# A change to a kernel

A Trainium2 kernel in Tile for eight cores. Each change is traced through the code before it is run; then its result is given, and at the end why.

## The inputs

From the reference program:

~~~python
kernel_name = 'mk_adaln_d2_jaxref_r8_508d01'
~~~

The reference program's inputs, by name, type and shape, before any split over the cores:

~~~text
L0_attn_x: bfloat16 [32, 256, 128]
L0_attn_Wq: bfloat16 [128, 128]
L0_attn_bq: bfloat16 [128]
L0_attn_Wk: bfloat16 [128, 128]
L0_attn_bk: bfloat16 [128]
L0_attn_Wv: bfloat16 [128, 128]
L0_attn_bv: bfloat16 [128]
L0_attn_Wo: bfloat16 [128, 128]
L0_attn_bo: bfloat16 [128]
L0_attn_slopes: bfloat16 [16]
L0_ffn_router_weight: bfloat16 [128, 16]
L0_ffn_gate_up_proj: bfloat16 [16, 128, 128]
L0_ffn_gate_up_proj_bias: bfloat16 [16, 128]
L0_ffn_down_proj: bfloat16 [16, 64, 128]
L0_ffn_down_proj_bias: bfloat16 [16, 128]
L0_c: bfloat16 [32, 128]
L0_wmod: bfloat16 [128, 768]
L1_attn_W_query: bfloat16 [16, 128, 8]
L1_attn_W_key: bfloat16 [16, 128, 8]
L1_attn_W_val: bfloat16 [16, 128, 8]
L1_attn_W_out: bfloat16 [16, 8, 128]
L1_ffn_router_w: bfloat16 [16, 128]
L1_ffn_Wg: bfloat16 [16, 128, 64]
L1_ffn_Wu: bfloat16 [16, 128, 64]
L1_ffn_Wd: bfloat16 [16, 64, 128]
L1_ffn_Sg: bfloat16 [128, 256]
L1_ffn_Su: bfloat16 [128, 256]
L1_ffn_Sd: bfloat16 [256, 128]
L1_ffn_shared_gate_w: bfloat16 [128, 1]
L1_c: bfloat16 [32, 128]
L1_wmod: bfloat16 [128, 768]
~~~

## The kernel

This version passes the check below.

~~~python
import functools
import math
from contextlib import ExitStack
import numpy as np
import concourse.bass as bass
from concourse import mybir
from concourse.kernels.custom_comms.operand import DstId, remote_transfer
from concourse.libnrt import (
    PhysicalAddress,
    get_dma_mask_from_physical,
    logical_to_physical_core_id,
)
AF = mybir.ActivationFunctionType
ALU = mybir.AluOpType
F32 = mybir.dt.float32
BF = mybir.dt.bfloat16
HF = mybir.dt.float16
RSQ8 = 1.0 / math.sqrt(8.0)
CORES = ("core_a", "core_b", "hbm")
PEF = 0.85
GLIM = 7.0 * 1.702 / (1.0 + math.exp(-7.0 * 1.702))
def input_shard_spec():
    return {
        "L0_attn_x": (CORES, None, None),
        "L0_c": (CORES, None),
        "L1_c": (CORES, None),
    }
@functools.cache
def _route(logical, node_parity):
    rank = logical % 8
    ps = logical_to_physical_core_id(logical, node_parity, trn_type="TRN2")
    pd = logical_to_physical_core_id(logical - rank, node_parity, trn_type="TRN2")
    return rank, PhysicalAddress.from_phys(pd), get_dma_mask_from_physical(ps, pd)
def kernel(tc, ins, outs):
    with ExitStack() as es:
        _body(tc, ins, outs[0], es)
def _body(tc, ins, out, es):
    nc = tc.nc
    V, S, G, T = nc.vector, nc.scalar, nc.gpsimd, nc.tensor
    cst = es.enter_context(tc.sbuf_pool(name="cst", bufs=1))
    wk = es.enter_context(tc.sbuf_pool(name="wk", bufs=2))
    psc = es.enter_context(tc.psum_pool(name="psc", bufs=2))
    pcp = es.enter_context(tc.psum_pool(name="pc", bufs=1))
    pfp = es.enter_context(tc.psum_pool(name="pf", bufs=3))
    drp = es.enter_context(tc.tile_pool(name="dr", bufs=2, space=bass.MemoryType.DRAM))
    def c_tile(shape, dt, name):
        return cst.tile(shape, dt, name=name)
    es.enter_context(tc.manual_schedule(engines={
        mybir.EngineType.PE, mybir.EngineType.DVE, mybir.EngineType.Pool, mybir.EngineType.Activation}))
    def load(dst, src, eng=None):
        (eng or nc.sync).dma_start(out=dst, in_=src)
    x0 = c_tile([128, 8, 128], BF, "x0")
    xr = ins["L0_attn_x"].rearrange("b (p t) d -> p b (t d)", t=2)
    arrive = {}
    def first(key, dst, src):
        load(dst, src)
        arrive[key] = 3.0 + .38 * len(arrive)
    cT = c_tile([128, 2, 4], BF, "cT")
    wm = [c_tile([128, 768], BF, f"wm{l}") for l in range(2)]
    wqkvo = c_tile([128, 4, 128], BF, "wqkvo")
    bq = c_tile([128, 1], BF, "bq")
    bcol = c_tile([128, 1], BF, "bcol")
    bo = c_tile([1, 128], BF, "bo")
    slp = c_tile([128, 16], BF, "slp")
    def first_x(b):
        first(f"x{b}", x0[:, 2 * b:2 * b + 2, :].rearrange("p t d -> p (t d)"), xr[:, b])
    first("c0", cT[:, 0], ins["L0_c"].rearrange("b d -> d b"))
    first_x(0)
    first("Wq", wqkvo[:, 0, :], ins["L0_attn_Wq"][:, :])
    first("wm0", wm[0][:], ins["L0_wmod"][:, :])
    first("Wk", wqkvo[:, 1, :], ins["L0_attn_Wk"][:, :])
    first("bq", bq[:], ins["L0_attn_bq"][:].unsqueeze(1))
    first("Wv", wqkvo[:, 2, :], ins["L0_attn_Wv"][:, :])
    first("slp", slp[:], ins["L0_attn_slopes"][:].partition_broadcast(128))
    first_x(1)
    first_x(2)
    first("Wo", wqkvo[:, 3, :], ins["L0_attn_Wo"][:, :])
    first("bv", bcol[:], ins["L0_attn_bv"][:].unsqueeze(1))
    first("bo", bo[:], ins["L0_attn_bo"][:].unsqueeze(0))
    first_x(3)
    first("c1", cT[:, 1], ins["L1_c"].rearrange("b d -> d b"))
    first("wm1", wm[1][:], ins["L1_wmod"][:, :])
    rwb = [c_tile([128, 16], BF, "rwb0"), c_tile([128, 1], BF, "rwb1")]
    rw = [c_tile([128, 16], F32, "rw0"), c_tile([128, 17], F32, "rw1")]
    load(rwb[0][:], ins["L0_ffn_router_weight"][:, :])
    gu0 = c_tile([128, 16, 128], BF, "gu0")
    load(gu0[:], ins["L0_ffn_gate_up_proj"].rearrange("e d f -> d e f"))
    gbr = c_tile([128, 16, 64], BF, "gbr")
    ubr = c_tile([128, 16, 64], BF, "ubr")
    gub = ins["L0_ffn_gate_up_proj_bias"].rearrange("e (f t) -> t (e f)", t=2)
    wd = [c_tile([128, 8, 128], BF, "wd0"), c_tile([128, 10, 128], BF, "wd1")]
    load(wd[0][:], ins["L0_ffn_down_proj"].rearrange("(c e) f d -> (e f) c d", e=2))
    db = c_tile([128, 128], BF, "db")
    w1 = c_tile([128, 3, 16, 8], BF, "w1")
    for i, n in enumerate(("query", "key", "val")):
        load(w1[:, i], ins["L1_attn_W_" + n].rearrange("h d k -> d h k"))
    w1o = c_tile([128, 128], BF, "w1o")
    load(w1o[:], ins["L1_attn_W_out"].rearrange("h v e -> (h v) e"))
    rw1r = c_tile([16, 128], BF, "rw1r")
    load(rw1r[:], ins["L1_ffn_router_w"][:, :])
    load(rwb[1][:], ins["L1_ffn_shared_gate_w"][:, :])
    wg1 = c_tile([128, 1280], BF, "wg1")
    wu1 = c_tile([128, 1280], BF, "wu1")
    for t, e, s in ((wg1, "Wg", "Sg"), (wu1, "Wu", "Su")):
        load(t[:, 0:1024].rearrange("p (e f) -> p e f", e=16), ins["L1_ffn_" + e].rearrange("e d f -> d e f"))
        load(t[:, 1024:1280], ins["L1_ffn_" + s][:, :])
    load(wd[1][:, 0:8], ins["L1_ffn_Wd"].rearrange("(c e) f d -> (e f) c d", e=2))
    load(wd[1][:, 8:10], ins["L1_ffn_Sd"].rearrange("(c p) d -> p c d", p=128))
    identf = c_tile([128, 128], F32, "identf")
    identh = c_tile([128, 128], HF, "identh")
    identb = c_tile([128, 128], BF, "identb")
    mhalf = c_tile([128, 1], F32, "mhalf")
    hmask = c_tile([128, 4], F32, "hmask")
    kpi = c_tile([128, 2], mybir.dt.int32, "kpi")
    ones2 = c_tile([128, 256], BF, "ones2")
    kp = c_tile([128, 2], F32, "kp")
    vx = [[c_tile([128, 2, 16, 10], BF if l == 0 else HF, f"vx{l}{b}") for b in range(4)] for l in range(2)]
    ev = [c_tile([128, 7, 256 * n], BF, f"ev{k}") for k, n in enumerate((2, 1, 1))]
    ev2 = [c_tile([128, 7, 256 * n], BF, f"ew{k}") for k, n in enumerate((2, 1, 1))]
    x1 = [c_tile([128, 8, 128], F32, f"x1_{l}") for l in range(2)]
    x2 = [c_tile([128, 8, 128], F32, "x2"), c_tile([128, 8, 128], BF, "y")]
    xin = [x0, x2[0]]
    now = [0.0]
    free = {"V": 0.0, "G": 0.0, "T": 0.0, "S": 0.0}
    psum_free = [0.0, 0.0, 0.0]
    ready_list = []
    LAT = 0.1
    class Task:
        def __init__(self, fn, eng, cost, deps=(), prio=0, al=False, fr=False, gcost=0.0, lat=0.0):
            self.fn, self.eng, self.cost, self.deps, self.prio = fn, eng, cost * (PEF if eng == "T" else 1.0), [x for x in deps if x is not None], prio
            self.al, self.fr, self.gcost, self.lat, self.end = al, fr, gcost, lat, None
            ready_list.append(self)
        def ok(self):
            t = now[0]
            for x in self.deps:
                if x.end is None or x.end + (x.lat if x.eng == self.eng else max(x.lat, LAT)) > t + 1e-9:
                    return False
            return not self.al or min(psum_free) <= t
        def emit(self, eng=None):
            eng = eng or self.eng
            cost = self.gcost if (self.eng in "XN" and eng == "G") else self.cost
            if self.al:
                psum_free[psum_free.index(min(psum_free))] = 1e9
            self.fn(eng) if self.eng in "XN" else self.fn()
            self.end = max(now[0], free[eng]) + cost
            free[eng] = self.end
            if self.fr:
                psum_free[psum_free.index(1e9)] = self.end + LAT
            if self in ready_list:
                ready_list.remove(self)
    def pick(eng):
        if free[eng] > now[0] + 1e-9:
            return
        own = [x for x in ready_list if (x.eng == eng or (eng == "V" and x.eng == "N")) and x.ok()]
        if own:
            return min(own, key=lambda x: x.prio).emit(eng)
        if eng in "VG":
            both = [x for x in ready_list if x.eng == "X" and x.ok()]
            if eng == "G":
                ahead = [x.prio for x in ready_list if x.eng in "VN" and x.ok()]
                both += [x for x in ready_list if x.eng == "N" and x.ok() and sum(p < x.prio for p in ahead) >= 3]
            if both:
                min(both, key=lambda x: x.prio).emit(eng)
    def engine(e):
        return V if e == "V" else G
    def ln_tasks(src, t0, l, k, dst, dep, prio):
        box = {}
        def stats():
            sv = wk.tile([128, 2, 6], F32, name="st", bufs=4)
            mv = box["mv"] = wk.tile([128, 2, 2], F32, name="mv", bufs=4)
            for t in range(2):
                V.bn_stats(sv[:, t, :], src[:, t0 + t, :])
            for t in range(2):
                V.bn_aggr(mv[:, t, :], sv[:, t, :])
        def rstd():
            rs = box["rs"] = wk.tile([128, 2], F32, name="rs", bufs=4)
            G.tensor_scalar(rs[:], box["mv"][:, :, 1], 1e-5, None, ALU.add)
            G.tensor_tensor(rs[:], rs[:], mhalf[:, 0:1].to_broadcast([128, 2]), ALU.pow)
        def norm(e):
            xn = box["xn"] = wk.tile([128, 2, 128], F32 if k else HF, name=f"xn{k}", bufs=3)
            for t in range(2):
                engine(e).tensor_scalar(xn[:, t, :], src[:, t0 + t, :], box["mv"][:, t, 0:1], box["rs"][:, t:t + 1],
                                        ALU.subtract, ALU.mult)
        def tr():
            box["pm"] = pfp.tile([128, 2, 128], F32 if k else HF, name="m_ln", tag="f")
            for t in range(2):
                T.transpose(box["pm"][:, t, :], box["xn"][:, t, :], (identf if k else identh)[:])
        def ev_():
            bb = t0 // 2
            V.tensor_scalar(dst[:], box["pm"][:].rearrange("p t d -> p (t d)"),
                            modc[l][:, k + 1, bb:bb + 1], modc[l][:, k, bb:bb + 1], ALU.mult, ALU.add)
        x = Task(stats, "V", .7, [dep], prio)
        x = Task(rstd, "G", .95, [x, marks["idn"]], prio - .5)
        x = Task(norm, "N", .5, [x], prio, gcost=1.55)
        x = Task(tr, "T", .34 if k else .22, [x, marks["idn"]], prio, al=True)
        return Task(ev_, "V", .34, [x, marks["modc"][l]], prio, fr=True)
    qk = {}
    def pre_tasks(l, b, dep, prio):
        hT = wk.tile([128, 256], HF, name="hT1", bufs=3)
        qm = wk.tile([128, 4, 256], HF, name="qm", bufs=4)
        kT = wk.tile([128, 256], HF, name="kT", bufs=4)
        box = {}
        x = ln_tasks(xin[l], 2 * b, l, 0, hT, dep, prio)
        def qkm():
            pm = box["qk"] = pfp.tile([128, 2, 256], F32, name="m_qk", tag="f")
            T.matmul(pm[:, 0, :], lhsT=wqT[l], rhs=hT[:], start=True, stop=True)
            T.matmul(pm[:, 1, :], lhsT=wkT[l], rhs=hT[:], start=True, stop=True)
        def qke():
            q = box["q"] = wk.tile([128, 256], HF, name="q", bufs=3)
            if l == 0:
                V.tensor_scalar(q[:], box["qk"][:, 0, :], bqf[:], None, ALU.add)
            else:
                V.tensor_copy(q[:], box["qk"][:, 0, :])
        def kke():
            V.tensor_copy(kT[:], box["qk"][:, 1, :])
        def kv():
            pm = box["kv"] = pfp.tile([128, 256], F32, name="m_v", tag="f")
            for kt in range(2):
                T.matmul(pm[:, 128 * kt:128 + 128 * kt], lhsT=hT[:, 128 * kt:128 * kt + 128], rhs=wvT[l], start=True, stop=True)
        def kve():
            pm = box["kv"]
            dst = vx[l][b][:].rearrange("p k h c -> p (k h) c")[:, :, 0:8]
            src = pm[:].rearrange("p (kh d) -> p kh d", d=8)
            if l == 0 and not exact[0]:
                V.tensor_tensor(dst, src, eb[:].rearrange("p k h -> p (k h)").unsqueeze(2).to_broadcast([128, 32, 8]), ALU.mult)
            else:
                V.tensor_copy(dst, src)
        def fin(half):
            for i in (2 * half, 2 * half + 1):
                V.tensor_scalar(qm[:, i, :], box["q"][:], hmask[:, i:i + 1], None, ALU.mult)
        h = x
        x = Task(qkm, "T", .45, [x] + marks["wqk"][l], prio, al=True)
        y = Task(qke, "V", .4, [x], prio)
        y = Task(kke, "V", .34, [y], prio, fr=True)
        y = Task(lambda: fin(0), "V", .4, [y], prio)
        f1 = Task(lambda: fin(1), "V", .4, [y], prio)
        z = Task(kv, "T", .25, [h] + marks["wv"][l], prio, al=True)
        z = Task(kve, "V", .34, [z], prio, fr=True)
        qk[l, b] = (qm, kT, y, f1, z)
    ctxs = {}
    class Unit:
        def __init__(self, mm, act, mm_cost, act_cost, table, after=None):
            self.mm, self.act, self.mc, self.ac, self.table, self.after = mm, act, mm_cost * PEF, act_cost, table, after
    exact = [False]
    zs = [c_tile([128, 4, 32, 2], F32, f"zs{l}") for l in range(2)]
    zc = c_tile([128, 4, 32, 2], F32, "zc")
    zok = c_tile([128, 2], F32, "zok")
    zbf = c_tile([128, 2], BF, "zbf")
    zall = c_tile([128, 8, 2], BF, "zall")
    zmin = c_tile([128, 1], BF, "zmin")
    zint = c_tile([1, 1], mybir.dt.int32, "zint")
    kcol = c_tile([128, 2, 128], F32, "kcol")
    kci = c_tile([128, 2, 128], mybir.dt.int32, "kci")
    sl8 = c_tile([128, 16], F32, "sl8")
    def range_tasks(l):
        lo, hi = ((2.0 ** -40, 2.0 ** 60), (2.0 ** -60, 2.0 ** 100))[l]
        def rng():
            V.tensor_scalar(zc[:], zs[l][:], lo, hi, ALU.max, ALU.min)
            V.tensor_tensor(zc[:], zc[:], zs[l][:], ALU.is_equal)
            V.tensor_reduce(zok[:, l:l + 1], zc[:].rearrange("p b h c -> p (b h c)"), mybir.AxisListType.X, ALU.min)
            if l == 1:
                V.tensor_copy(zbf[:], zok[:])
        Task(rng, "V", .8, [last_cn[0]], 34.5)
    def units_e(l, b):
        qm, kT, _, _, _ = qk[l, b]
        out = []
        for u in range(8):
            i, jp = u // 2, u % 2
            box = {}
            def mm(i=i, jp=jp, box=box):
                s = box["s"] = psc.tile([128, 2, 2, 256], F32, name="s", tag="sc")
                for kt in range(2):
                    for jj in range(2):
                        j = 2 * jp + jj
                        T.matmul(s[:, jj, kt, :], lhsT=kT[32 * j:32 * j + 32, 128 * kt:128 * kt + 128],
                                 rhs=qm[32 * j:32 * j + 32, i, :], start=True, stop=True, tile_position=(32 * j, 0))
            def act(box=box):
                p = box["p"] = wk.tile([128, 2, 2, 256], BF, name="p", bufs=5)
                S.activation(p[:], box["s"][:], AF.Exp, scale=RSQ8)
            def act_exact(i=i, jp=jp, box=box):
                s = psc.tile([128, 2, 2, 256], F32, name="s", tag="sc")
                for jj in range(2):
                    j = 2 * jp + jj
                    for qt in range(2):
                        T.matmul(s[:, jj, qt, :], lhsT=qm[32 * j:32 * j + 32, i, 128 * qt:128 * qt + 128],
                                 rhs=kT[32 * j:32 * j + 32, :], start=True, stop=True, tile_position=(32 * j, 0))
                st, mx = xst, xmx
                for jj in range(2):
                    h = 4 * (2 * jp + jj) + i
                    for qt in range(2):
                        if l == 0:
                            V.scalar_tensor_tensor(st[:, jj, qt, :], kcol[:].rearrange("p t k -> p (t k)"), sl8[:, h:h + 1], s[:, jj, qt, :], ALU.mult, ALU.add)
                        else:
                            V.tensor_copy(st[:, jj, qt, :], s[:, jj, qt, :])
                V.tensor_reduce(mx[:], st.rearrange("p j q k -> p (j q) k"), mybir.AxisListType.X, ALU.max)
                V.tensor_tensor(st.rearrange("p j q k -> p (j q) k"), st.rearrange("p j q k -> p (j q) k"),
                                mx[:].unsqueeze(2).to_broadcast([128, 4, 256]), ALU.subtract)
                pq = xpq
                S.activation(pq, st, AF.Exp, scale=RSQ8)
                pt = psc.tile([128, 2, 2, 256], HF, name="s", tag="sc")
                for jj in range(2):
                    for kt in range(2):
                        for qt in range(2):
                            T.transpose(pt[:, jj, kt, 128 * qt:128 * qt + 128], pq[:, jj, qt, 128 * kt:128 * kt + 128], identh[:])
                p = box["p"] = wk.tile([128, 2, 2, 256], BF, name="p", bufs=5)
                V.tensor_copy(p[:], pt[:])
            def pv(i=i, jp=jp, box=box, u=u):
                if u == 0:
                    ctxs[l, b] = pcp.tile([128, 2, 16, 10], F32, name="ctx")
                ctx, p = ctxs[l, b], box["p"]
                for jj in range(2):
                    h = 4 * (2 * jp + jj) + i
                    for qt in range(2):
                        for kt in range(2):
                            T.matmul(ctx[:, qt, h, :], lhsT=p[:, jj, kt, 128 * qt:128 * qt + 128], rhs=vx[l][b][:, kt, h, :],
                                     start=(kt == 0), stop=(kt == 1))
            def after(exp, pv=pv, u=u):
                deps = [exp, qk[l, b][4], last_cn[0] if u == 0 else None]
                x = Task(pv, "T", .2, deps, -900)
                if u == 7:
                    chain(l, b, x)
            if exact[0]:
                mm, act = (lambda: None), act_exact
            out.append(Unit(mm, act, .43, .91, 0, after))
        return out
    last_cn = [None]
    cns = []
    def chain(l, b, pv):
        prio = PRIO[l, b]
        box = {}
        def norm():
            ctx = ctxs[l, b]
            rz = wk.tile([128, 2, 16], F32, name="rz")
            if not exact[0]:
                V.tensor_copy(zs[l][:, b], ctx[:, :, :, 8:10].rearrange("p q h c -> p (q h) c"))
            V.reciprocal(rz[:], ctx[:, :, :, 8])
            cn = box["cn"] = wk.tile([128, 2, 128], HF, name="cn")
            V.tensor_tensor(cn[:].rearrange("p q (h d) -> p (q h) d", h=16), ctx[:].rearrange("p q h c -> p (q h) c")[:, :, 0:8],
                            rz[:].rearrange("p q h -> p (q h)").unsqueeze(2).to_broadcast([128, 32, 8]), ALU.mult)
        def tr():
            box["pm"] = pfp.tile([128, 2, 128], HF, name="m_ct", tag="f")
            for qt in range(2):
                T.transpose(box["pm"][:, qt, :], box["cn"][:, qt, :], identh[:])
        def ce():
            box["cT"] = wk.tile([128, 2, 128], HF, name="cT_")
            V.tensor_copy(box["cT"][:], box["pm"][:])
        def wo():
            pm = box["pm"] = pfp.tile([128, 2, 128], F32, name="m_o", tag="f")
            for qt in range(2):
                T.matmul(pm[:, qt, :], lhsT=box["cT"][:, qt, :], rhs=wog[l][:, b, :], start=True, stop=(l == 1))
                if l == 0:
                    T.matmul(pm[:, qt, :], lhsT=ones2[:, 0:128], rhs=bob[:, b, :], start=False, stop=True)
        def res():
            V.tensor_tensor(x1[l][:, 2 * b:2 * b + 2, :], box["pm"][:], xin[l][:, 2 * b:2 * b + 2, :], ALU.add)
        x = last_cn[0] = Task(norm, "V", .75, [pv], -900)
        cns.append(x)
        if len(cns) in (4, 8) and not exact[0]:
            range_tasks(l)
        x = Task(tr, "T", .25, [x], prio, al=True)
        x = Task(ce, "V", .2, [x], prio, fr=True)
        x = Task(wo, "T", .26, [x, marks["wo", l]], prio, al=True)
        x = Task(res, "V", .34, [x], prio, fr=True)
        route_tasks(l, b, x, prio)
    ff = {}
    ydone = {}
    wqueue = []
    class Later:
        eng, lat, end = "S", 0.0, None
    def units_w(l, b):
        f = ff[l, b]
        wb = f["wb"] = wk.tile([128, 9, 256], HF, name="wb", bufs=4)
        for c0 in (0, 4, 8):
            n = min(4, 9 - c0)
            box = {}
            def mm(c0=c0, n=n, box=box):
                s = box["s"] = psc.tile([128, 4, 256], F32, name="wbp", tag="sc")
                for k in range(n):
                    T.matmul(s[:, k, :], lhsT=selw[:, c0 + k, :], rhs=wTs[b][:], start=True, stop=True)
            def act(c0=c0, n=n, box=box):
                S.copy(wb[:, c0:c0 + n, :], box["s"][:, 0:n, :])
            def after(x, c0=c0, n=n):
                for c in range(c0, c0 + n):
                    f["wk"][c].end = x.end
            wqueue.append(Unit(mm, act, n * .22, .06 + .213 * n, None, after))
    def route_tasks(l, b, dep, prio):
        nr = 16 if l == 0 else 17
        hF = wk.tile([128, 256], F32, name="hF", bufs=2)
        hT = wk.tile([128, 256], HF, name="hT2", bufs=4)
        f = ff[l, b] = dict(hT=hT)
        spread = (l, b) in SPREAD
        box = {}
        x = ln_tasks(x1[l], 2 * b, l, 2, hF, dep, prio)
        def cast(e):
            engine(e).tensor_copy(hT[:], hF[:])
        f["h"] = Task(cast, "N", .2, [x], prio, gcost=.3)
        def rmm():
            pm = box["pm"] = pfp.tile([128, 2, 17], F32, name="m_r", tag="f")
            for t in range(2):
                T.matmul(pm[:, t, 0:nr], lhsT=hF[:, 128 * t:128 * t + 128], rhs=rw[l][:], start=True, stop=True)
        def top2():
            pm = box["pm"]
            m8 = wk.tile([128, 2, 8], F32, name="m8")
            for t in range(2):
                V.max(m8[:, t, :], pm[:, t, 0:16])
            mask = box["mask"] = wk.tile([128, 2, 17], F32, name="mask", bufs=4)
            ms = wk.tile([128, 2, 1], F32, name="ms")
            V.tensor_tensor(ms[:], m8[:, :, 0:1], m8[:, :, 1:2], ALU.add)
            V.tensor_tensor(mask[:, :, 0:16], pm[:, :, 0:16], m8[:, :, 1:2].to_broadcast([128, 2, 16]), ALU.is_ge)
            d = box["d"] = wk.tile([128, 2, 17], F32, name="d")
            V.scalar_tensor_tensor(d[:, :, 0:16], ms[:].to_broadcast([128, 2, 16]), -0.5, pm[:, :, 0:16], ALU.mult, ALU.add)
            if l == 1:
                V.memset(mask[:, :, 16:17], 1.0)
                V.tensor_scalar(d[:, :, 16:17], pm[:, :, 16:17], 0.5, None, ALU.mult)
        def tanh():
            tt = box["tt"] = wk.tile([128, 2, 17], F32, name="tt")
            S.activation(tt[:, :, 0:nr], box["d"][:, :, 0:nr], AF.Tanh)
        def w2():
            w = box["w"] = wk.tile([128, 2, 17], HF, name="w2")
            V.scalar_tensor_tensor(w[:, :, 0:nr], box["tt"][:, :, 0:nr], 1.0, box["mask"][:, :, 0:nr], ALU.add, ALU.mult)
        def wtr():
            box["pm"] = pfp.tile([17, 2, 128], HF, name="m_wT", tag="f")
            for t in range(2):
                T.transpose(box["pm"][0:nr, t, :], box["w"][:, t, 0:nr], identh[:])
        def wout():
            wT = f["wT"] = wTs[b]
            V.tensor_scalar(wT[0:nr, :], box["pm"][0:nr].rearrange("p t q -> p (t q)"), 0.5, None, ALU.mult)
            if spread:
                return
            wdr = drp.tile([17, 256], HF, name="wdr", bufs=4)
            wb = f["wb"] = wk.tile([128, 9, 256], HF, name="wb", bufs=4)
            load(wdr[0:nr, :], wT[0:nr, :])
            for e in range(2):
                load(wb[64 * e:64 * e + 64, 0:8, :], wdr[e:16:2, :].partition_broadcast(64))
            if l == 1:
                load(wb[:, 8, :], wdr[16, :].partition_broadcast(128))
        x = Task(rmm, "T", .2, [x, marks["rw", l]], prio, al=True)
        x = Task(top2, "V", .7, [x], prio, fr=True)
        x = f["tanh"] = Task(tanh, "S", .2, [x], prio)
        x = Task(w2, "V", .15, [x], prio)
        x = Task(wtr, "T", .2, [x], prio, al=True)
        x = Task(wout, "V", .2, [x], prio, fr=True, lat=0.0 if spread else 6.2)
        f["wk"] = [Later() for _ in range(10)] if spread else [x] * 10
        if spread:
            f["wsrc"] = x
    def units_s(l, b):
        nch = 8 if l == 0 else 10
        f = ff[l, b]
        hT = f["hT"]
        f["sg"] = wk.tile([128, 10, 256], HF, name="sg", bufs=4)
        sg = f["sg"]
        f["sunits"] = {}
        out = []
        for c0 in range(0, nch, 4):
            n = min(4, nch - c0)
            box = {}
            def mm(c0=c0, n=n, box=box):
                s = box["s"] = psc.tile([128, 4, 256], F32, name="sgp", tag="sc")
                for k in range(n):
                    c = c0 + k
                    if l == 0:
                        wgt = gu0[:].rearrange("p e (f t) -> p e f t", t=2)[:, 2 * c:2 * c + 2, :, 0]
                        T.matmul(s[:, k, :], lhsT=wgt, rhs=hT[:], start=True, stop=False)
                        T.matmul(s[:, k, :], lhsT=gbr[:, 2 * c:2 * c + 2, :].rearrange("p e f -> p (e f)"), rhs=ones2[:, 0:256], start=False, stop=True)
                    else:
                        T.matmul(s[:, k, :], lhsT=wg1[:, 128 * c:128 * c + 128], rhs=hT[:], start=True, stop=True)
            def act(c0=c0, n=n, box=box):
                S.activation(sg[:, c0:c0 + n, :], box["s"][:, 0:n, :], AF.Silu, scale=(1.702 if l == 0 else 1.0))
            def after(x, c0=c0, n=n):
                for c in range(c0, c0 + n):
                    f["sunits"][c] = x
                if c0 + n == nch:
                    up_tasks(l, b)
            out.append(Unit(mm, act, n * .18 * (2 if l == 0 else 1), .06 + .213 * n, 18, after))
        return out
    def up_tasks(l, b):
        prio = PRIO[l, b]
        nst = 4 if l == 0 else 5
        f = ff[l, b]
        hT, sg = f["hT"], f["sg"]
        act = wk.tile([128, 10, 256], HF, name="act", bufs=3)
        us, gws, ucs, gls = {}, {}, {}, {}
        def glin(k):
            gls[k] = wk.tile([128, 2, 256], HF, name="gl", bufs=3)
            V.tensor_scalar(gls[k][:], sg[:, 2 * k:2 * k + 2, :], GLIM, 1.0 / 1.702, ALU.min, ALU.mult)
        def gate_w(k, e):
            wb = f["wb"]
            cs = slice(2 * k, 2 * k + 2)
            gws[k] = wk.tile([128, 2, 256], HF, name="gw", bufs=6)
            wbs = wb[:, cs, :] if k < 4 else wb[:, 8:9, :].to_broadcast([128, 2, 256])
            engine(e).tensor_tensor(gws[k][:], gls[k][:] if l == 0 else sg[:, cs, :], wbs, ALU.mult)
        def u_mm(k):
            u = us[k] = pfp.tile([128, 2, 256], F32, name="u", tag="f")
            for i in range(2):
                c = 2 * k + i
                if l == 0:
                    wup = gu0[:].rearrange("p e (f t) -> p e f t", t=2)[:, 2 * c:2 * c + 2, :, 1]
                    T.matmul(u[:, i, :], lhsT=wup, rhs=hT[:], start=True, stop=False)
                    T.matmul(u[:, i, :], lhsT=ubr[:, 2 * c:2 * c + 2, :].rearrange("p e f -> p (e f)"), rhs=ones2[:, 0:256], start=False, stop=True)
                else:
                    T.matmul(u[:, i, :], lhsT=wu1[:, 128 * c:128 * c + 128], rhs=hT[:], start=True, stop=True)
        def clip(k):
            ucs[k] = wk.tile([128, 2, 256], HF, name="uc", bufs=4)
            V.tensor_scalar(ucs[k][:], us[k][:], -6.0, 8.0, ALU.max, ALU.min)
        def prod(k):
            V.tensor_tensor(act[:, 2 * k:2 * k + 2, :], us[k][:] if k not in ucs else ucs[k][:], gws[k][:], ALU.mult)
        def copy(k):
            ucs[k] = wk.tile([128, 2, 256], HF, name="uc", bufs=4)
            S.copy(ucs[k][:], us[k][:])
        ps, cl = [], []
        for k in range(nst):
            su = f["sunits"][2 * k + 1]
            pk = prio + .01 * k
            fw = f["wk"][2 * k if k < 4 else 8]
            g = Task(functools.partial(glin, k), "V", .21, [fw, su, ps[k - 3] if k >= 3 else None], pk) if l == 0 else None
            g = Task(functools.partial(gate_w, k), "X", .34, [g, fw, su], pk, gcost=1.11)
            u = Task(functools.partial(u_mm, k), "T", .78 if l == 0 else .4, [fw, f["h"]] + ([ps[k - 2]] if k >= 2 else []) + ([g] if l == 1 else []), pk + .02, al=True)
            if l == 0:
                u = Task(functools.partial(clip, k), "V", .6, [u], pk, fr=True)
                ps.append(Task(functools.partial(prod, k), "V", .34, [u, g], pk))
            elif (l, b) in SPREAD and k % 2:
                u = Task(functools.partial(copy, k), "S", .5, [u], pk, fr=True)
                ps.append(Task(functools.partial(prod, k), "V", .34, [u, g], pk))
            else:
                ps.append(Task(functools.partial(prod, k), "V", .61, [u, g], pk, fr=True))
        box = {}
        nch = 2 * nst
        def down(t):
            if t == 0:
                box["pm"] = pfp.tile([128, 2, 128], F32, name="m_d", tag="f")
            pm = box["pm"]
            for c in range(nch):
                T.matmul(pm[:, t, :], lhsT=act[:, c, 128 * t:128 * t + 128], rhs=wd[l][:, c, :], start=(c == 0), stop=(l == 1 and c == nch - 1))
            if l == 0:
                T.matmul(pm[:, t, :], lhsT=f["wT"][:, 128 * t:128 * t + 128], rhs=db[:], start=False, stop=True)
        def dmul():
            tmp = box["tmp"] = wk.tile([128, 2, 128], F32, name="tmp")
            V.tensor_tensor(tmp[:], box["pm"][:], gbs[l][:, b:b + 1, :].to_broadcast([128, 2, 128]), ALU.mult)
        def dadd(e):
            engine(e).tensor_tensor(x2[l][:, 2 * b:2 * b + 2, :], box["tmp"][:], x1[l][:, 2 * b:2 * b + 2, :], ALU.add)
        x = Task(lambda: down(0), "T", .086 * (nch + 1), ps[-3:], prio, al=True)
        x = Task(lambda: down(1), "T", .086 * (nch + 1), [x], prio)
        x = Task(dmul, "V", .34, [x], prio, fr=True)
        x = ydone[l, b] = Task(dadd, "N", .34, [x], prio, gcost=.65)
        if l == 0:
            pre_tasks(1, b, x, prio)
    PRIO = {(l, b): 10 * (4 * l + b) for l in range(2) for b in range(4)}
    PRIO[1, 3] = 35
    SPREAD = ((1, 2), (1, 3))
    class Arrival:
        eng, lat = "Q", 0.0
        def __init__(self, key):
            self.end = arrive[key]
    arrive["rw"] = 20.0
    dma = {k: Arrival(k) for k in arrive}
    def ident():
        G.memset(mhalf[:], -0.5)
        G.memset(identf[:], 1.0)
        G.affine_select(out=identf[:], in_=identf[:], compare_op=ALU.is_equal, fill=0.0, base=0, pattern=[[-1, 128]], channel_multiplier=1)
        G.tensor_copy(identh[:], identf[:])
        G.tensor_copy(identb[:], identf[:])
    def iota():
        G.iota(kpi[:], pattern=[[1, 2]], base=0, channel_multiplier=2)
    def hm():
        V.reduce_sum(hmask[:], identf[:].rearrange("p (j i r) -> p i j r", j=4, i=4), axis=mybir.AxisListType.XY)
        V.memset(ones2[:], 1.0)
    idn = Task(ident, "G", 1.0, [], -990)
    iot = Task(iota, "G", .1, [], -980)
    hmt = Task(hm, "V", .5, [idn], -700)
    modc = [c_tile([128, 4, 4], F32, f"modc{l}") for l in range(2)]
    wog = [c_tile([128, 4, 128], HF, f"wog{l}") for l in range(2)]
    gbs = [c_tile([128, 4, 128], F32, f"gbs{l}") for l in range(2)]
    gaps = [c_tile([4, 256], HF, f"gr_{l}") for l in range(2)]
    sel = c_tile([4, 4, 128], BF, "sel")
    selw = c_tile([128, 9, 128], HF, "selw")
    bob = c_tile([128, 4, 128], HF, "bob")
    br = c_tile([1, 128], F32, "br")
    wTs = [c_tile([128, 256], HF, f"wT{b}") for b in range(4)]
    sps = [c_tile([128, 2, 4], BF, f"sp{l}") for l in range(2)]
    wt0 = c_tile([128, 4, 128], BF, "wt0")
    bqf = c_tile([128, 1], F32, "bqf")
    slm = c_tile([128, 16], F32, "slm")
    eb = c_tile([128, 2, 16], F32, "eb")
    wqT = [wt0[:, 0, :], w1[:, 0].rearrange("p h k -> p (h k)")]
    wkT = [wt0[:, 1, :], w1[:, 1].rearrange("p h k -> p (h k)")]
    wvT = [wt0[:, 2, :], w1[:, 2].rearrange("p h k -> p (h k)")]
    woT = [wt0[:, 3, :], w1o[:]]
    def silu_c(l, dep, prio):
        ch = c_tile([128, 4], F32, f"ch{l}")
        th = c_tile([128, 4], F32, f"th{l}")
        sc_ = c_tile([128, 4], F32, f"sc_{l}")
        def split():
            V.scalar_tensor_tensor(sc_[:], th[:], 1.0, ch[:], ALU.add, ALU.mult)
            V.tensor_copy(sps[l][:, 0, :], sc_[:])
            V.tensor_tensor(sps[l][:, 1, :], sc_[:], sps[l][:, 0, :], ALU.subtract)
        x = Task(lambda: V.tensor_scalar(ch[:], cT[:, l], 0.5, None, ALU.mult), "V", .1, [dep], prio)
        x = Task(lambda: S.activation(th[:], ch[:], AF.Tanh), "S", .15, [x], prio)
        return Task(split, "V", .35, [x], prio)
    def mod_cols(l, deps, prio):
        box = {}
        def mm():
            pm = box["pm"] = pfp.tile([128, 4, 4], F32, name="m_mod", tag="f")
            for k, i in enumerate((0, 1, 3, 4)):
                for h in range(2):
                    T.matmul(pm[:, k, :], lhsT=wm[l][:, 128 * i:128 * i + 128], rhs=sps[l][:, h, :], start=(h == 0), stop=(h == 1))
        def evac():
            V.tensor_copy(modc[l][:, 0::2, :], box["pm"][:, 0::2, :])
            V.tensor_scalar(modc[l][:, 1::2, :], box["pm"][:, 1::2, :], 1.0, None, ALU.add)
        x = Task(mm, "T", .3, deps, prio, al=True)
        return Task(evac, "V", .2, [x], prio, fr=True)
    def mod_rows(l, deps, prio):
        box = {}
        s2 = c_tile([4, 256], F32, f"s2_{l}")
        ag = c_tile([4, 256], F32, f"ag_{l}")
        def mm():
            pm = box["pm"] = pfp.tile([4, 2, 128], F32, name="m_g", tag="f")
            for k, i in enumerate((2, 5)):
                for h in range(2):
                    T.matmul(pm[:, k, :], lhsT=sps[l][:, h, :], rhs=wm[l][:, 128 * i:128 * i + 128], start=(h == 0), stop=(h == 1))
        def clamp():
            pmf = box["pm"][:].rearrange("p a b -> p (a b)")
            V.tensor_scalar(s2[:], pmf, 0.0, 0.5, ALU.is_ge, ALU.subtract)
            V.scalar_tensor_tensor(ag[:], s2[:], 4.0, pmf, ALU.mult, ALU.mult)
        def clamp2():
            V.scalar_tensor_tensor(gaps[l][:], ag[:], 0.5, s2[:], ALU.max, ALU.mult)
        x = Task(mm, "T", .5, deps, prio, al=True)
        x = Task(clamp, "V", .75, [x], prio, fr=True)
        return Task(clamp2, "V", .34, [x], prio)
    def fold(l, half, deps, prio):
        bs = slice(2 * half, 2 * half + 2)
        box = {}
        def mm():
            ps = box["ps"] = pfp.tile([128, 2, 256], F32, name="gbc", tag="f")
            for b in range(2):
                T.matmul(ps[:, b, :], lhsT=sel[:, 2 * half + b, :], rhs=gaps[l][:], start=True, stop=True)
        def wo_():
            V.tensor_tensor(wog[l][:, bs], box["ps"][:, :, 0:128], woT[l].unsqueeze(1).to_broadcast([128, 2, 128]), ALU.mult)
        def bo_():
            V.tensor_tensor(bob[0:1, bs], box["ps"][0:1, :, 0:128], br[:].unsqueeze(1).to_broadcast([1, 2, 128]), ALU.mult)
        def gb_():
            V.tensor_copy(gbs[l][:, bs], box["ps"][:, :, 128:256])
        x = Task(mm, "T", .47, deps, prio, al=True)
        x = Task(wo_, "V", .34, [x], prio)
        if l == 0:
            x = Task(bo_, "V", .34, [x], prio)
        Task(gb_, "V", .34, [x], prio, fr=True)
        return x
    def tr_w(lo, hi, deps, prio):
        box = {}
        def mm():
            pm = box["pm"] = pfp.tile([128, hi - lo, 128], BF, name="m_wt", tag="f")
            for i in range(lo, hi):
                T.transpose(pm[:, i - lo, :], wqkvo[:, i, :], identb[:])
        x = Task(mm, "T", .11 * (hi - lo), [idn] + deps, prio, al=True)
        return Task(lambda: V.tensor_copy(wt0[:, lo:hi], box["pm"][:]), "V", .07 + .07 * (hi - lo), [x], prio, fr=True)
    def alibi():
        V.tensor_scalar(slm[:], slp[:], 255.0, 0.0, ALU.mult, ALU.max)
        V.tensor_copy(kp[:], kpi[:])
        V.tensor_copy(bqf[:], bq[:])
        for kt in range(2):
            V.scalar_tensor_tensor(eb[:, kt, :], slp[:], kp[:, kt:kt + 1], slm[:], ALU.mult, ALU.subtract)
    def bo_row():
        box = {}
        def mm():
            pm = box["pm"] = pfp.tile([1, 128], F32, name="m_bo", tag="f")
            T.matmul(pm[:], lhsT=bcol[:], rhs=woT[0], start=True, stop=False)
            T.matmul(pm[:], lhsT=ones2[0:1, 0:1], rhs=bo[:], start=False, stop=True)
        x = Task(mm, "T", .35, [wot, dma["bv"], dma["bo"], hmt], 1.2, al=True)
        return Task(lambda: V.tensor_copy(br[:], box["pm"][:]), "V", .2, [x], 1.2, fr=True)
    def rw_t(prio):
        box = {}
        def mm():
            box["pm"] = pfp.tile([128, 16], BF, name="m_rw", tag="f")
            T.transpose(box["pm"][:], rw1r[:], identb[0:16, 0:16])
        def evac():
            V.tensor_copy(rw[1][:, 0:16], box["pm"][:])
            V.tensor_copy(rw[1][:, 16:17], rwb[1][:])
        x = Task(mm, "T", .15, [idn, dma["rw"]], prio, al=True)
        return Task(evac, "V", .15, [x], prio, fr=True)
    def vones(l, b):
        if l == 0:
            G.tensor_copy(vx[0][b][:, :, :, 8:9], eb[:].unsqueeze(3))
            G.memset(vx[0][b][:, :, :, 9:10], 1.0)
        else:
            G.memset(vx[1][b][:, :, :, 8:10], 1.0)
    def sel_copy():
        G.tensor_copy(sel[:], identf[0:4, 0:4].unsqueeze(2).to_broadcast([4, 4, 128]))
        G.memset(bob[:], 0.0)
    def selw_a():
        G.tensor_copy(selw[:, 0:8].rearrange("p c (j f) -> p (c j) f", j=2), identf[:, 0:16].unsqueeze(2).to_broadcast([128, 16, 64]))
    def selw_b():
        G.tensor_copy(selw[:, 8, :], identf[:, 16:17].to_broadcast([128, 128]))
    x = silu_c(0, dma["c0"], -950)
    mc0 = mod_cols(0, [x, dma["wm0"]], -950)
    wqkt = tr_w(0, 2, [dma["Wq"], dma["Wk"]], -900)
    wvt = tr_w(2, 3, [dma["Wv"]], -880)
    x = Task(alibi, "V", .5, [dma["slp"], dma["bq"], iot], -890)
    ebt = Task(lambda: S.activation(eb[:], eb[:], AF.Exp), "S", .15, [x], -890)
    marks = {"modc": {0: mc0, 1: None}, "wqk": {0: [wqkt, hmt, x], 1: []}, "wv": {0: [wvt, ebt], 1: []}, "idn": idn}
    for b in range(4):
        Task(functools.partial(vones, 0, b), "G", .3, [ebt], -850 if b == 0 else 1)
        pre_tasks(0, b, dma[f"x{b}"], -880 if b == 0 else b)
    selt = Task(sel_copy, "G", 1.0, [idn], .5)
    wot = tr_w(3, 4, [dma["Wo"]], 1.2)
    br_ = bo_row()
    x = mod_rows(0, [mc0], 1.2)
    x = fold(0, 0, [x, selt, br_], 1.2)
    marks["wo", 0] = fold(0, 1, [x], 1.2)
    marks["rw", 0] = Task(lambda: V.tensor_copy(rw[0][:], rwb[0][:]), "V", .1, [dma["rw"]], 4)
    def pads(b):
        if b == 0:
            G.memset(gbr[:].bitcast(F32), 0.0)
            load(gbr[0:1].rearrange("p e f -> p (e f)"), gub[0:1, :])
        elif b == 1:
            G.memset(ubr[:].bitcast(F32), 0.0)
            G.memset(ubr[0:2], 1.0)
            load(ubr[0:1].rearrange("p e f -> p (e f)"), gub[1:2, :])
        elif b == 2:
            G.memset(db[:], 0.0)
            load(db[0:16, :], ins["L0_ffn_down_proj_bias"][:, :])
    for b in range(3):
        Task(functools.partial(pads, b), "G", (.5, 1.4, .2)[b], [], 1.5)
    for b in range(4):
        Task(functools.partial(G.memset, wTs[b][:], 0.0), "G", .3, [], 2)
    def layer1(dep):
        x = silu_c(1, dep, 4)
        Task(functools.partial(vones, 1, 0), "G", .2, [dep], 5)
        x = marks["modc"][1] = mod_cols(1, [x], 4)
        x = mod_rows(1, [x], 4)
        x = fold(1, 0, [x], 4)
        marks["wo", 1] = fold(1, 1, [x], 4)
        marks["rw", 1] = rw_t(4)
    layer1(qk[0, 3][4])
    for b in range(1, 4):
        Task(functools.partial(vones, 1, b), "G", .2, [], 5)
    Task(selw_a, "G", 1.0, [idn], 5)
    Task(selw_b, "G", .2, [idn], 5)
    for e in ev + ev2:
        ef = e[:].bitcast(F32)
        for r in range(7):
            Task(functools.partial(G.memset, ef[:, r, :], 0.0), "G", .22, [], 99)
    outr = out.rearrange("(r b) (p t) d -> p r b (t d)", r=8, t=2)
    def send(cc, ev, k, b0, nb, s0=0):
        src = x2[1][:, 2 * b0:2 * b0 + 2 * nb, :].rearrange("p t d -> p (t d)")
        for arm in tc.SwitchCoreId([mybir.EngineType.Pool], n=256):
            rank, pa0, mask = _route(arm.logical, arm.node_id_4 & 1)
            if rank == 0:
                cc.wait_inc(cc.sems[s0 + k], 7 * 8, acquire=[ev[k][:]])
            else:
                eng = [e for e in range(16) if mask >> e & 1][:8]
                cc.remote_dma_fused([remote_transfer(
                    dst_ids=[DstId(rid=pa0.rid, pnc=pa0.pnc)], dma_engine_mask=sum(1 << e for e in eng),
                    remote_sem=cc.sems[s0 + k].sem, src=src, dst=ev[k][:, rank - 1, :])])
        for b in range(nb):
            load(outr[:, 0, b0 + b], x2[1][:, 2 * (b0 + b):2 * (b0 + b) + 2, :].rearrange("p t d -> p (t d)"), S if b else None)
            load(outr[:, 1:8, b0 + b], ev[k][:, :, 256 * b:256 * b + 256], S if b else None)
    def run():
        todo = [(l, b) for l in range(2) for b in range(4)]
        sdone = set()
        sc_free = [0.0, 0.0]
        cur, queue = None, []
        table = 0
        acts = []
        n_done = 0
        while todo or queue or acts or ready_list:
            t = now[0]
            if min(sc_free) <= t and free["T"] <= t and len(acts) < 2:
                for f in ff.values():
                    x = f.get("wsrc")
                    if x is not None and x.end is not None and x.end + LAT <= t:
                        del f["wsrc"]
                        units_w(*[k for k in ff if ff[k] is f][0])
                if wqueue:
                    i = 0
                    while i < len(queue) and queue[i].table == 18:
                        i += 1
                    queue[i:i] = wqueue
                    wqueue.clear()
                elif not queue or (queue[0].table == 0 and len(queue) % 4 == 0):
                    for key, f in ff.items():
                        if key not in sdone and f["h"].end is not None and f["h"].end + LAT <= t:
                            sdone.add(key)
                            queue[:0] = units_s(*key)
                            break
                if (not queue and todo and todo[0] in qk and all(x.end is not None and x.end + LAT <= t for x in qk[todo[0]][2:4])):
                    queue = units_e(*todo.pop(0))
                if queue:
                    un = queue.pop(0)
                    sc_free[sc_free.index(min(sc_free))] = 1e9
                    un.mm()
                    free["T"] = t + un.mc
                    acts.append((un, t + un.mc + LAT))
            if free["S"] <= t:
                small = [x for x in ready_list if x.eng == "S" and x.ok()]
                if small:
                    min(small, key=lambda x: x.prio).emit()
                elif acts and acts[0][1] <= t:
                    un, _ = acts.pop(0)
                    start = max(t, free["S"] + 1.28) if un.table not in (None, table) else t
                    table = table if un.table is None else un.table
                    un.act()
                    x = Task(lambda: None, "S", 0.0)
                    ready_list.remove(x)
                    x.end = free["S"] = start + un.ac
                    sc_free[sc_free.index(1e9)] = x.end + LAT
                    un.after(x)
            for k in "TVG":
                pick(k)
            now[0] += .05
    run()
    flat = ev[0][:].rearrange("p r f -> p (r f)")
    xst = flat[:, 0:2048].bitcast(F32).rearrange("p (j q k) -> p j q k", j=2, q=2)
    xpq = flat[:, 2048:3072].bitcast(HF).rearrange("p (j q k) -> p j q k", j=2, q=2)
    xmx = c_tile([128, 4], F32, "xmx")
    cc = es.enter_context(tc.collective(replica_groups=[list(range(8))], shared_outs=[e[:] for e in ev + ev2] + [zall[:]], sems=7))
    cc.wait_entry_barrier(synchronizes=[e[:] for e in ev + ev2] + [zall[:]])
    cc.remote_dma_broadcast_einops(zall[:], zbf[:], remote_sem=cc.sems[6], repeat="R p f -> S p R f")
    chunks = sorted(enumerate(((0, 2), (2, 1), (3, 1))), key=lambda c: max(ydone[1, b].end for b in range(c[1][0], sum(c[1]))))
    for k, (b0, nb) in chunks:
        send(cc, ev, k, b0, nb)
    cc.wait_inc(cc.sems[6], 16, acquire=[zall[:]])
    V.tensor_reduce(zmin[:], zall[:].rearrange("p r l -> p (r l)"), mybir.AxisListType.X, ALU.min)
    zps = pfp.tile([1, 1], F32, name="m_z", tag="f")
    T.matmul(zps[:], lhsT=zmin[:], rhs=ones2[:, 0:1], start=True, stop=True)
    V.tensor_copy(zint[:], zps[:])
    n_ok = nc.values_load(zint[0:1, 0:1], min_val=0, max_val=128)
    with tc.If(n_ok < 128, preferred_fallthrough_block=False):
        exact[0] = True
        qk.clear()
        ff.clear()
        cns.clear()
        last_cn[0] = None
        for b in range(4):
            G.memset(wTs[b][:], 0.0)
            for l in range(2):
                G.memset(vx[l][b][:, :, :, 8:10], 1.0)
        G.iota(kci[:], pattern=[[1, 2], [2, 128]], base=0, channel_multiplier=0)
        V.tensor_copy(kcol[:], kci[:])
        V.tensor_scalar(sl8[:], slp[:], math.sqrt(8.0), None, ALU.mult)
        for b in range(4):
            pre_tasks(0, b, None, b)
        run()
        for k, (b0, nb) in chunks:
            send(cc, ev2, k, b0, nb, 3)
~~~

## The check

Each version is built for the chip and then run in the instruction-level simulator with its race detector on. The run must end, and the outputs must be finite and agree with the reference within bounds. A version can fail by a data race, a semaphore race, a deadlock, NaN or inf, wrong values, a read of memory that it has not written, or a refusal by the build. The simulator fills memory that was never written with NaN and refuses most reads of bytes that still belong to an earlier tile. Tile gives a tile its slot at its first write; tiles of one tag take their slots in the order in which the code first writes them, while other ready work may be reordered; a deadlock over slots is found when the kernel is built.

## Change 1, to the kernel above

~~~diff
--- before.py
+++ after.py
@@ -242,6 +242,13 @@
         def __init__(self, mm, act, mm_cost, act_cost, table, after=None):
             self.mm, self.act, self.mc, self.ac, self.table, self.after = mm, act, mm_cost * PEF, act_cost, table, after
     exact = [False]
+    gath = [None]
+    class Ranges:
+        eng, lat, src, n = "V", 0.0, None, 0
+        @property
+        def end(self):
+            return self.src.end if len(cns) == 8 and self.src is not None else None
+    rngt = [Ranges()]
     zs = [c_tile([128, 4, 32, 2], F32, f"zs{l}") for l in range(2)]
     zc = c_tile([128, 4, 32, 2], F32, "zc")
     zok = c_tile([128, 2], F32, "zok")
@@ -260,7 +267,7 @@
             V.tensor_reduce(zok[:, l:l + 1], zc[:].rearrange("p b h c -> p (b h c)"), mybir.AxisListType.X, ALU.min)
             if l == 1:
                 V.tensor_copy(zbf[:], zok[:])
-        Task(rng, "V", .8, [last_cn[0]], 34.5)
+        rngt[0].src = Task(rng, "V", .8, [last_cn[0]], 34.5)
     def units_e(l, b):
         qm, kT, _, _, _ = qk[l, b]
         out = []
@@ -543,6 +550,9 @@
         x = ydone[l, b] = Task(dadd, "N", .34, [x], prio, gcost=.65)
         if l == 0:
             pre_tasks(1, b, x, prio)
+        elif not exact[0] and b < 2 and (1, 1 - b) in ydone:
+            gath[0] = Task(lambda: begin(), "G", 2.0, [ydone[1, 0], ydone[1, 1]] + evset, -1)
+            Task(lambda: flags(), "G", .7, [gath[0], rngt[0]], -1)
     PRIO = {(l, b): 10 * (4 * l + b) for l in range(2) for b in range(4)}
     PRIO[1, 3] = 35
     SPREAD = ((1, 2), (1, 3))
@@ -734,10 +744,11 @@
         Task(functools.partial(vones, 1, b), "G", .2, [], 5)
     Task(selw_a, "G", 1.0, [idn], 5)
     Task(selw_b, "G", .2, [idn], 5)
+    evset = []
     for e in ev + ev2:
         ef = e[:].bitcast(F32)
         for r in range(7):
-            Task(functools.partial(G.memset, ef[:, r, :], 0.0), "G", .22, [], 99)
+            evset.append(Task(functools.partial(G.memset, ef[:, r, :], 0.0), "G", .22, [], 99))
     outr = out.rearrange("(r b) (p t) d -> p r b (t d)", r=8, t=2)
     def send(cc, ev, k, b0, nb, s0=0):
         src = x2[1][:, 2 * b0:2 * b0 + 2 * nb, :].rearrange("p t d -> p (t d)")
@@ -750,6 +761,7 @@
                 cc.remote_dma_fused([remote_transfer(
                     dst_ids=[DstId(rid=pa0.rid, pnc=pa0.pnc)], dma_engine_mask=sum(1 << e for e in eng),
                     remote_sem=cc.sems[s0 + k].sem, src=src, dst=ev[k][:, rank - 1, :])])
+    def store(ev, k, b0, nb):
         for b in range(nb):
             load(outr[:, 0, b0 + b], x2[1][:, 2 * (b0 + b):2 * (b0 + b) + 2, :].rearrange("p t d -> p (t d)"), S if b else None)
             load(outr[:, 1:8, b0 + b], ev[k][:, :, 256 * b:256 * b + 256], S if b else None)
@@ -806,17 +818,27 @@
             for k in "TVG":
                 pick(k)
             now[0] += .05
+    coll = []
+    def begin():
+        coll.append(es.enter_context(tc.collective(replica_groups=[list(range(8))], shared_outs=[e[:] for e in ev + ev2] + [zall[:]], sems=7)))
+        cc = coll[0]
+        cc.wait_entry_barrier(synchronizes=[e[:] for e in ev + ev2] + [zall[:]])
+        send(cc, ev, 0, 0, 2)
+    def flags():
+        cc = coll[0]
+        cc.remote_dma_broadcast_einops(zall[:], zbf[:], remote_sem=cc.sems[6], repeat="R p f -> S p R f")
     run()
+    cc = coll[0]
     flat = ev[0][:].rearrange("p r f -> p (r f)")
     xst = flat[:, 0:2048].bitcast(F32).rearrange("p (j q k) -> p j q k", j=2, q=2)
     xpq = flat[:, 2048:3072].bitcast(HF).rearrange("p (j q k) -> p j q k", j=2, q=2)
     xmx = c_tile([128, 4], F32, "xmx")
-    cc = es.enter_context(tc.collective(replica_groups=[list(range(8))], shared_outs=[e[:] for e in ev + ev2] + [zall[:]], sems=7))
-    cc.wait_entry_barrier(synchronizes=[e[:] for e in ev + ev2] + [zall[:]])
-    cc.remote_dma_broadcast_einops(zall[:], zbf[:], remote_sem=cc.sems[6], repeat="R p f -> S p R f")
     chunks = sorted(enumerate(((0, 2), (2, 1), (3, 1))), key=lambda c: max(ydone[1, b].end for b in range(c[1][0], sum(c[1]))))
     for k, (b0, nb) in chunks:
-        send(cc, ev, k, b0, nb)
+        if k:
+            send(cc, ev, k, b0, nb)
+    for k, (b0, nb) in chunks:
+        store(ev, k, b0, nb)
     cc.wait_inc(cc.sems[6], 16, acquire=[zall[:]])
     V.tensor_reduce(zmin[:], zall[:].rearrange("p r l -> p (r l)"), mybir.AxisListType.X, ALU.min)
     zps = pfp.tile([1, 1], F32, name="m_z", tag="f")
@@ -841,3 +863,4 @@
         run()
         for k, (b0, nb) in chunks:
             send(cc, ev2, k, b0, nb, 3)
+            store(ev2, k, b0, nb)
~~~

### Trace

1. The diff, hunk by hunk.
 - Hunk 1 adds `gath`, class `Ranges` with property `end`, and `rngt`. These are host-side objects and hold no memory.
 - Hunk 2 stores the `rng` task in `rngt[0].src`.
 - Hunk 3, in `up_tasks`, creates two Pool tasks, `begin()` and `flags()`, once batches 0 and 1 of layer 1 both have a `ydone` entry.
 - Hunk 4 collects the 42 memset tasks of `ev + ev2` into `evset`.
 - Hunk 5 splits `send` into `send` (switch, wait or remote DMA) and `store` (DMAs to `out`).
 - Hunk 6 defines `coll`, `begin` and `flags`. It moves the collective's entry, the entry barrier, chunk 0's send and the flag broadcast into the schedule. Chunks 1 and 2 are sent after `run()`, then all three are stored. Buffers: `ev`, `ev2`, `zall`, `zbf`, `x2[1]`. Semaphores: `cc.sems[0..2]` and `[6]`.
 - Hunk 7 adds `store(ev2, ...)` in the exact branch.

2. Names at call time. `up_tasks` reads `evset`, `begin` and `flags`, all assigned later in `_body`. It is called only from `after` in `units_s`, which runs inside `run()`. The first `run()` stands after `def flags()`, and `evset = []` stands before that. `begin` calls `send(cc, ev, 0, 0, 2)` with its own local `cc`. After the run, `cc = coll[0]` needs a filled list, which step 3 checks.

3. Is the gather task created exactly once? `ydone[l, b]` is set just before the test.
 - If (1,0) comes first, `(1, 1) in ydone` is false and nothing happens. At (1,1), `(1, 0) in ydone` is true and both tasks are made. The reverse order works the same way.
 - For b = 2 and 3, `b < 2` is false.
 - For l = 0 the first branch is taken.
 - In the exact run `not exact[0]` is false, so leftover `ydone` keys do no harm.
 `run()` loops while `ready_list` is non-empty, so it cannot end before both tasks are emitted. `coll[0]` exists afterwards.

4. Can `flags` be emitted before `zbf` is written? Its dependency is `rngt[0]`, whose `end` is `self.src.end if len(cns) == 8 and self.src is not None else None`.
 - After the fourth chain, `src` is layer 0's task, but the count is 4, so `end` is None. At counts 5 to 7 it is still None.
 - At the eighth chain `cns.append(x)` is followed at once by `range_tasks(l)`. That replaces `src` with layer 1's task, whose `end` is None. No `ok()` runs in between.
 - `todo` is ordered with layer 0 first, so the eighth chain has l = 1, and that `rng` executes `V.tensor_copy(zbf[:], zok[:])`.
 `end` becomes a number only when this copy has been traced, so the broadcast follows it in the trace and gets the read-after-write wait. `Ranges` also carries `eng` and `lat`, which `ok()` reads. This closes.

5. Can the barrier be passed while a local memset could still overwrite remote data? `begin` depends on `[ydone[1, 0], ydone[1, 1]] + evset`.
 - `evset` holds 3 + 3 tiles times 7 rows, or 42 tasks, each covering `ef[:, r, :]`. Every row of all six buffers is therefore traced before `begin`.
 - Pool instructions alone are no completion fence: the Trainium skill's GPSIMD page says that one Q7 core may start the next instruction while others still write. Tracing order would therefore not suffice.
 - `wait_entry_barrier(synchronizes=[e[:] for e in ev + ev2] + [zall[:]])` names those same buffers, and the memsets are recorded accesses of them.
 The memsets have priority 99 and no dependencies, and `pick` runs any ready own Pool task before an "X" task, so they are not starved.

6. Is chunk 0's source complete? The send reads `x2[1][:, 0:4]`. `dadd` of batches 0 and 1 writes slices 0:2 and 2:4, on Vector or on Pool. Both tasks are dependencies, so both writes are traced earlier and the DMA's read waits for them. Later `dadd` tasks write 4:6 and 6:8, which are disjoint from the bytes in flight. No write-after-read remains in the normal run.

7. Does rank 0 hang when its Pool stops in mid-schedule at `cc.wait_inc(cc.sems[s0 + k], 7 * 8, acquire=[ev[k][:]])`?
 - For k = 0 the seven other ranks give 8 increments each, one per engine of the 8-engine mask, or 56.
 - Each sender needs the entry barrier and its own batches 0 and 1. It needs nothing that rank 0 does after the barrier.
 - Every core reaches the barrier from local work only. Rank 0's Vector, Tensor and Scalar queues may stall behind Pool results such as `rstd`, but none of these holds up a sender.
 The flag broadcast of rank 0 comes later in its Pool queue. The other ranks wait for it only at `cc.wait_inc(cc.sems[6], 16, ...)`, after their sends 1 and 2. The wait graph has no cycle.

8. Could one semaphore meet increments from two sources? `sems[0]` is used by chunk 0, `sems[1]` and `sems[2]` by the later two, `sems[3..5]` by the exact branch and `sems[6]` by the flags. Chunk 0 is sent once: `if k:` skips it after the run. The post-run sends keep the order of `chunks` less k = 0, and every wait has its own semaphore. Each count of 56 and the 16 still have the same senders.

9. Stores. `store` reads `ev[k][:, :, ...]` after all three sends have been traced.
 - On rank 0 the `acquire` in the Pool arm makes the store follow the wait.
 - On the other ranks `ev` holds the memset zeros, so no unwritten byte is read.
 - `outr` indices are `b0 + b` = 0, 1, 2, 3, each once.
 - The Scalar-queue stores are traced after `run()`, so they cannot block an activation of the normal run.

10. Scratch reuse. `xst` and `xpq` are views of `ev[0]`, written only in the exact run, which is traced after `store(ev, 0, ...)`. On rank 0 all remote writes to `ev[0]` were waited for. On other ranks nothing remote targets it. The exact run rewrites `x2[1]` after recorded sends and stores.

11. Control flow in mid-schedule. `tc.SwitchCoreId([mybir.EngineType.Pool], n=256)` now stands between pool-tile uses, with wk and PSUM tiles live across it.
 - Its arms contain only the wait or the remote DMA, and allocate no tile.
 - The exact branch of the base already traces pool tiles and wdr DMAs after the collective was entered, so the context does not forbid them.
 - On the exit stack the collective is still the last entry, so it unwinds first.
 - Queue order on Vector, Tensor and Scalar is the traced order, and the releases of pf and wk tiles follow that order. A longer Pool delay shifts times only.
 The host costs 2.0 and .7 are estimates and decide emission order; semaphores follow the recorded accesses. How the builder joins the arms with live tiles is not printed, so a small risk stays.

12. Remote writes beside DMA transposes: the Trainium skill's page on hangs warns of that pair. Every transpose here is `T.transpose` on TensorE, and no load asks for a DMA transpose, so the warning does not apply.

13. Weighing. No fault was found. The riskiest new access is chunk 0's remote write into rank 0's `ev[0]` during the schedule. It is closed by the `evset` dependency together with `synchronizes=` at the barrier. The second is the broadcast of `zbf`, closed by `len(cns) == 8` in `Ranges.end`. The forecast is that the version passes, with the mid-schedule switch as the residual risk.

Verdict before the run: it passes the check (chance of passing: 80 in 100).

### Result

The version passed the check.

## Why change 1 passed

A near version failed with a data race:

~~~text
concourse.bass_interp.WorkerRaceCondition: Worker process crashed during simulation: 1 (exit code 1)
Worker 1 raised bass_rust.RaceCondition: Multi-core race on ev0_184: prior op issued by core 0, current op issued by core 6 (detected on core 0)
WRITE(ev0_184) without proper synchronization with prior op WRITE(ev0_184) which is core 0 Pool instruction #44, but this WRITE is only synchronized with core 0 Pool instructions through #4.
Prior Instruction I-411 :  PL Memset out=[dt.float32@ev0_184_set+1280:[[1792, 128], [1, 256]]] mode=Const constant=0  layer=timed_kernel
[cut]
~~~

From that version to this one:

~~~diff
--- before.py
+++ after.py
@@ -819,11 +819,15 @@
                 pick(k)
             now[0] += .05
-    cc = es.enter_context(tc.collective(replica_groups=[list(range(8))], shared_outs=[e[:] for e in ev + ev2] + [zall[:]], sems=7))
+    coll = []
     def begin():
+        coll.append(es.enter_context(tc.collective(replica_groups=[list(range(8))], shared_outs=[e[:] for e in ev + ev2] + [zall[:]], sems=7)))
+        cc = coll[0]
         cc.wait_entry_barrier(synchronizes=[e[:] for e in ev + ev2] + [zall[:]])
         send(cc, ev, 0, 0, 2)
     def flags():
+        cc = coll[0]
         cc.remote_dma_broadcast_einops(zall[:], zbf[:], remote_sem=cc.sems[6], repeat="R p f -> S p R f")
     run()
+    cc = coll[0]
     flat = ev[0][:].rearrange("p r f -> p (r f)")
     xst = flat[:, 0:2048].bitcast(F32).rearrange("p (j q k) -> p j q k", j=2, q=2)
~~~

The change moves the collective into the running Pool schedule, so the easiest break is a peer's write into core 0's `ev[0]` landing before core 0's own zeroing of it. Two things prevent that here. `begin` depends on `[ydone[1, 0], ydone[1, 1]] + evset`, so all 42 memsets are traced first. And `coll.append(es.enter_context(tc.collective(...)))` stands inside `begin()`, so the collective is also entered after those memsets, just before `cc.wait_entry_barrier(synchronizes=...)`.

The near version kept that barrier call in `begin` but entered the collective before `run()`, ahead of every scheduled task. Its message says that core 6's write to `ev0_184` "is only synchronized with core 0 Pool instructions through #4", while the memset I-411 is Pool instruction #44. The only lines that differ are the place of entry and the `cc = coll[0]` bindings. So what a core tells its peers through the barrier covers its work on the shared buffers up to the collective's entry, not up to the wait call. This rule comes from the message and the two-version comparison. That the entry itself issues the ready signal is the likely mechanism; its lines are not printed.

The flags hold separately: `Ranges.end` stays None until `len(cns) == 8` and the layer 1 `rng`, which writes `zbf`, has been traced.

On a chip. No chip run of this version is shown, and a pass in the simulator leaves that open.

The trace in hindsight. The forecast was right, but the protecting line was only partly found. Step 5 rests on "names those same buffers, and the memsets are recorded accesses of them"; the near version made the same call with those names and raced, so the entry inside `begin` decides, which the trace nowhere credits. Step 13 repeats the same incomplete reason when it says that the write into `ev[0]` is closed by `evset` together with `synchronizes=`.

False: step 7, "Does rank 0 hang when its Pool stops": `cc.wait_inc` executes nothing by default and holds no engine, inside the arm too; this core's later accesses of the acquired buffers wait. In the normal run, for `ev[k]` these are the stores, and for `zall` it is the `V.tensor_reduce`, not the `cc.wait_inc(cc.sems[6], 16, ...)` line that the step names. Any Pool delay from `cc.wait_inc` that step 11 assumed falls with it, though its conclusion stands. The count 7 * 8 = 56 is right. Step 9's "follow the wait" holds through `acquire` and, after the join, the largest count.

Step 11 rested on unprinted arm joining; the pass settles that for the checker. Steps 3, 4 and 8 hold. The numbers recount correctly: 6 tiles by 7 rows is the 42 of steps 1 and 5, and 8 senders by 2 is the 16 of step 8.

To carry over. When a collective is moved into a running schedule, check where it is entered as well as where its entry barrier is waited for: local writes to the shared buffers that this barrier is to order before the peers' writes must be traced before the entry.
